# A change to a kernel

A Trainium2 kernel in Tile. Each change is traced through the code before it is run; then its result is given, and at the end why.

## The inputs

From the reference program:

~~~python
kernel_name = 'mk_macaron_d1_jaxref_r4_628b62'
_drawn_inputs = setup_inputs
def setup_inputs(seed: int=0):
    np.random.seed(seed)
    _w = jnp.asarray
    def _L0_attn_setup():
        import jax, jax.numpy as jnp
        import numpy as np
        N_HEAD = 16
        EPS = 1e-05
        ROPE_BASE = 10000.0
        key = jax.random.key(seed)
        ks = jax.random.split(key, 6)
        B, T, C = (2, 512, 256)
        s = 0.02
        return {'x': jax.random.normal(ks[0], (B, T, C), dtype=jnp.float32), 'wq': jax.random.normal(ks[1], (C, C), dtype=jnp.float32) * s, 'wk': jax.random.normal(ks[2], (C, C), dtype=jnp.float32) * s, 'wv': jax.random.normal(ks[3], (C, C), dtype=jnp.float32) * s, 'wproj': jax.random.normal(ks[4], (C, C), dtype=jnp.float32) * s, 'g_rms': jnp.ones((C // N_HEAD,), dtype=jnp.float32)}
    _L0_attn_in = _L0_attn_setup()
    def _L0_ffn_setup():
        import jax, jax.numpy as jnp
        import numpy as np
        D_MODEL = 256
        EXPERT_DIM = 1024
        N_EXPERTS = 8
        CAP_FACTOR = 0.5
        key = jax.random.key(seed)
        ks = jax.random.split(key, 7)
        inp = {'input': jax.random.normal(ks[0], (4, 1024, D_MODEL), dtype=jnp.float32), 'w_switch': jax.random.normal(ks[1], (D_MODEL, N_EXPERTS), dtype=jnp.float32) * 0.02, 'b_switch': jnp.zeros((N_EXPERTS,), jnp.float32), 'w1': jax.random.normal(ks[2], (N_EXPERTS, D_MODEL, EXPERT_DIM), dtype=jnp.float32) * 0.02, 'b1': jnp.zeros((N_EXPERTS, EXPERT_DIM), jnp.float32), 'w2': jax.random.normal(ks[3], (N_EXPERTS, EXPERT_DIM, D_MODEL), dtype=jnp.float32) * 0.02, 'b2': jnp.zeros((N_EXPERTS, D_MODEL), jnp.float32)}
        return inp
    _L0_ffn_in = _L0_ffn_setup()
    _d = {'L0_attn_x': _L0_attn_in['x'], 'L0_attn_wq': _L0_attn_in['wq'], 'L0_attn_wk': _L0_attn_in['wk'], 'L0_attn_wv': _L0_attn_in['wv'], 'L0_attn_wproj': _L0_attn_in['wproj'], 'L0_attn_g_rms': _L0_attn_in['g_rms'], 'L0_ffn_w_switch': _L0_ffn_in['w_switch'], 'L0_ffn_b_switch': _L0_ffn_in['b_switch'], 'L0_ffn_w1': _L0_ffn_in['w1'], 'L0_ffn_b1': _L0_ffn_in['b1'], 'L0_ffn_w2': _L0_ffn_in['w2'], 'L0_ffn_b2': _L0_ffn_in['b2']}
    _x0 = _d['L0_attn_x']
    _d['L0_attn_x'] = jax.random.normal(jax.random.fold_in(jax.random.key(seed), 1), (8, 1024, 256), dtype=_x0.dtype)
    del _x0
    return _d
def setup_inputs(seed=0):
    import zlib
    import numpy as np
    out = dict(_drawn_inputs(seed))
    spreads = {'L0_attn_g_rms': (1.0, 0.6),
     'L0_ffn_b_switch': (0.0, 0.1),
     'L0_ffn_b1': (0.0, 0.1),
     'L0_ffn_b2': (0.0, 0.1)}
    factors = {'L0_attn_wq': 4.119, 'L0_attn_wk': 4.151, 'L0_attn_wv': 2.873}
    for name, (base, spread) in spreads.items():
        noise = np.random.default_rng([zlib.crc32(name.encode()), seed]).standard_normal(out[name].shape)
        drawn = base * np.exp(spread * noise) if base else spread * noise
        out[name] = jnp.asarray(drawn.astype(out[name].dtype))
    for name, factor in factors.items():
        out[name] = (out[name] * factor).astype(out[name].dtype)
    return out
~~~

## The kernel

This version passes the check below. Parts that the changes do not touch are left out, as marked.

~~~python
from itertools import chain
import concourse.bass as bass
import concourse.tile as tile
from concourse import mybir
from concourse.masks import make_identity
F32 = mybir.dt.float32
F32R = mybir.dt.float32r
F16 = mybir.dt.float16
BF16 = mybir.dt.bfloat16
I32 = mybir.dt.int32
U32 = mybir.dt.uint32
AF = mybir.ActivationFunctionType
ALU = mybir.AluOpType
AX = mybir.AxisListType
PSUM = bass.MemoryType.PSUM
DRAM = bass.MemoryType.DRAM
P = 128
B = 8
T = 1024
D = 256
NTOK = B * T
NT = T // P
E = 8
HID = 1024
NJ = HID // P
CAP = NTOK // (2 * E)
NST = CAP // P
NSLOT = E * NST
EPS = 1e-5
BIG = 1.0e5
NH = 16
HD = 16
VH = HD + 1
CG = 32
NG = NH * CG // P
# ... lines 36 to 42 stand in the diff
    for _ in steps:
        pass
def staggered(gens, every):
    gens = list(gens)
    live, n = [], 0
    while gens or live:
        if gens and (n % every == 0 or not live):
            live.append(gens.pop(0))
        for g in list(live):
            try:
                next(g)
# ... lines 54 to 57 left out
class Block:
    def __init__(self, nc, tc, a, ctx):
        self.nc, self.tc, self.a = nc, tc, a
        self.cp = ctx.enter_context(tc.tile_pool(name="const", bufs=1))
        self.dp = ctx.enter_context(tc.tile_pool(name="dram", bufs=1, space=DRAM))
        self.constants()
    def constants(self):
        nc, cp, a = self.nc, self.cp, self.a
        nc.scalar.preload_act_table_set("natural_log_exp_and_others")
        self.ident = cp.tile([P, P], F32, name="ident")
        make_identity(nc, self.ident)
        self.ones = cp.tile([P, P], BF16, name="ones")
        nc.vector.memset(self.ones, 1.0)
        self.tri = cp.tile([P, P], BF16, name="tri")
        nc.vector.memset(self.tri, 1.0)
        nc.gpsimd.affine_select(
            self.tri, self.tri, pattern=[[1, P]], compare_op=ALU.is_ge,
            fill=0.0, base=0, channel_multiplier=-1,
        )
        ii = cp.tile([P, P], I32, name="ii")
        nc.gpsimd.iota(ii, pattern=[[1, P]], base=0, channel_multiplier=0)
        self.iota = cp.tile([P, P], BF16, name="iota")
        nc.vector.tensor_copy(self.iota, ii)
        self.iota32 = cp.tile([P, NSLOT], F32, name="iota32")
        nc.vector.tensor_copy(self.iota32, ii[:, :NSLOT])
        self.tidx = cp.tile([P, B * NT], F32, name="tidx")
        nc.vector.tensor_scalar(self.tidx, ii[:, : B * NT], 1.0, None, ALU.add)
        self.down = cp.tile([P, NT, E], F32, name="down")
        self.base = cp.tile([P, NT, E], F32, name="base")
# ... lines 87 to 96 left out
        self.bsw = cp.tile([P, E], F32, name="bsw")
# ... lines 98 to 115 left out
    def ln_stats(self, pool, x, n, tag, res):
        nc = self.nc
        st = pool.tile([P, n, 6], F32, tag=tag + "st", name=tag + "st")
        mv = pool.tile([P, n, 2], F32, tag=tag + "mv", name=tag + "mv")
        for i in range(n):
            nc.vector.bn_stats(st[:, i], x[:, i])
            nc.vector.bn_aggr(mv[:, i], st[:, i])
            if i % 4 == 3 and i + 1 < n:
                yield
        ve = pool.tile([P, n], F32, tag=tag + "ve", name=tag + "ve")
        nc.vector.tensor_scalar(ve, mv[:, :, 1], EPS, None, ALU.add)
        y = self.rsqrt_start(pool, ve, [P, n], tag)
        yield
        self.rsqrt_end(pool, ve, y, [P, n], tag)
        res.extend((mv, y))
    def shift(self, pool, mv, rs, n, tag):
        nb = pool.tile([P, n], F32, tag=tag + "nb", name=tag + "nb")
        self.nc.vector.scalar_tensor_tensor(nb, mv[:, :, 0], -1.0, rs, ALU.mult, ALU.mult)
        return nb
    def normalize_act(self, out, x, nb, rs, i):
        self.nc.scalar.activation(
            out, x[:, i], AF.Identity, scale=rs[:, i : i + 1], bias=nb[:, i : i + 1]
        )
    def normalize(self, out, x, mv, rs, i):
        return self.nc.vector.tensor_scalar(
            out, x[:, i], mv[:, i, 0:1], rs[:, i : i + 1], ALU.subtract, ALU.mult
        )
    def split(self, hi, lo, src, busy=False):
        if busy:
            self.nc.vector.tensor_copy(hi, src)
        else:
            self.nc.scalar.copy(hi, src)
        self.nc.vector.tensor_tensor(lo, src, hi.bitcast(F32), ALU.subtract)
    def mm3(self, out, lhs, rhs, start, stop):
        (lh, ll), (rh, rl) = lhs, rhs
        mm = self.nc.tensor.matmul
        mm(out, lh, rh, start=start, stop=False)
        mm(out, lh, rl, start=False, stop=False)
        mm(out, ll, rh, start=False, stop=stop)
    def route_begin(self, pool):
        self.runc = pool.tile([P, E], F32, name="runc")
        self.acc = pool.tile([P, 2 * NSLOT], F32, name="acc")
        self.route_reset()
# ... lines 159 to 175 stand in the diff
            for k in range(2):
                for c in range(2):
                    o = (2 * k + c) * CG
                    nc.tensor.matmul(
                        pl[o : o + CG], self.wsw[:, c], xt[:, c, k], start=True, stop=True, skip_group_check=True
# ... lines 181 to 187 stand in the diff
                    self.normalize(xn[:, k], x8, mv, rs, pair * 2 + k)
                else:
                    self.normalize_act(xn[:, k], x8, nb, rs, pair * 2 + k)
            yield
            pt = psp.tile([P, 2, 2, P], F32, tag=tags[0], name="rt")
            for k in range(2):
                for c in range(2):
                    nc.tensor.transpose(pt[:, c, k], xn[:, k, c * P : (c + 1) * P], self.ident)
            xt = pool.tile([P, 2, 2, P], F32, tag="rxT", name="rxT", bufs=2 + self.rb // 4)
            copy(xt, pt)
            yield
            if before:
                logits(*before)
# ... lines 201 to 288 stand in the diff
    def route_end(self, pool):
        nc = self.nc
        f = pool.tile([P, NSLOT], F32, tag="idxf", name="idxf")
        nc.vector.tensor_scalar(f, self.acc[:, :NSLOT], float(P), float(-P), ALU.mult, ALU.add)
        nc.vector.tensor_tensor(f, f, self.acc[:, NSLOT:], ALU.add)
        rd = pool.tile([P, NSLOT], U32, tag="rd", name="rd")
        nc.vector.tensor_scalar(rd, f, 0.0, None, ALU.max)
        nc.vector.tensor_scalar(self.acc[:, :NSLOT], self.acc[:, :NSLOT], 0.5, BIG, ALU.is_lt, ALU.mult)
        wr = pool.tile([P, NSLOT], U32, tag="wr", name="wr")
        nc.vector.tensor_tensor(f, f, self.acc[:, :NSLOT], ALU.add)
        nc.vector.tensor_copy(wr, f)
        return rd, wr
    def route_all(self, src, dst, width=4, begin=None):
        nc, tc = self.nc, self.tc
        self.rb = 2 * width
        with tc.tile_pool(name="ra", bufs=width, reuse_waits="tile") as pool, tc.tile_pool(name="rap", bufs=4, space=PSUM, reuse_waits="tile") as psp:
            def group(g):
# ... lines 306 to 312 stand in the diff
    def weights(self, e):
        nc, a, pool = self.nc, self.a, self.wx
        w1 = pool.tile([P, 2, HID], F32, tag="w1", name="w1", bufs=1)
        nc.sync.dma_start(w1, a["w1"][e].rearrange("(c p) h -> p c h", p=P))
        w2 = pool.tile([P, NJ, D], F32, tag="w2", name="w2", bufs=1)
        nc.sync.dma_start(w2, a["w2"][e].rearrange("(j p) d -> p j d", p=P))
        yield
        w1h = pool.tile([P, 2, HID], F32R, tag="w1h", name="w1h", bufs=2)
        w1l = pool.tile([P, 2, HID], F32R, tag="w1l", name="w1l", bufs=2)
        w2h = pool.tile([P, NJ, D], F32R, tag="w2h", name="w2h", bufs=2)
        w2l = pool.tile([P, NJ, D], F32R, tag="w2l", name="w2l", bufs=2)
        self.w[e] = w1h, w1l, w2h, w2l
        for c in range(2):
            for f in range(2):
                s = slice(f * HID // 2, (f + 1) * HID // 2)
                self.split(w1h[:, c, s], w1l[:, c, s], w1[:, c, s])
                yield
        for f in range(4):
            s = slice(f * NJ // 4, (f + 1) * NJ // 4)
            self.split(w2h[:, s], w2l[:, s], w2[:, s])
            yield
    def rows(self, pool, psp, src, rd, e):
        nc = self.nc
        xg = pool.tile([P, NST, D], F32, tag="xg", name="xg", bufs=2)
        for s in range(NST):
            k = e * NST + s
            ins = nc.gpsimd.indirect_dma_start(
                out=xg[:, s], out_offset=None, in_=src,
# ... lines 341 to 343 left out
            if e == 1:
                self.tc.add_manual_dep(
                    ins.ins, self.first,
                    mybir.DependencyInfo(mybir.DependencyClass.Sync, mybir.DependencyReason.DATA), reason="rows of expert 0 first",
# ... lines 348 to 350 left out
        yield from self.ln_stats(pool, xg, NST, "e", stats)
        mv, rs = stats
# ... lines 353 to 359 left out
        xh = pool.tile([P, 2, NST, P], F32R, tag="xh", name="xh", bufs=2)
        xl = pool.tile([P, 2, NST, P], F32R, tag="xl", name="xl", bufs=2)
        for c in range(2):
            pt = psp.tile([P, NST, P], F32, tag="t", name="et", bufs=1)
# ... lines 364 to 379 left out
    def experts(self, src, dst, rd, wr, begin=None):
        nc, tc = self.nc, self.tc
        with tc.tile_pool(name="ex", bufs=2, reuse_waits="tile") as pool, \
                tc.tile_pool(name="exp", bufs=2, space=PSUM, reuse_waits="tile") as psp:
# ... lines 384 to 387 left out
            def second(e, j, h, py):
                w2h, w2l = self.w[e][2:]
                hh, hl = h
                for s in range(NST):
                    ss = slice(s * P, (s + 1) * P)
# ... lines 393 to 409 left out
                if e == E - 1:
                    before, *mid, last = writes[-NST - 1 :]
                    sync = mybir.DependencyInfo(mybir.DependencyClass.Sync, mybir.DependencyReason.DATA)
                    for m, ins in enumerate(mid[1:]):
                        for o in mid[: m + 1]:
                            tc.declare_no_dep(ins, o, reason="different rows")
                        tc.add_manual_dep(ins, before.name, sync, reason="rows of the experts before")
                    for ins in mid:
                        tc.add_manual_dep(last, ins.name, sync, reason="readers wait for the last")
            for e in range(E):
                fill = iter(())
                if e + 1 < E:
                    fill = chain(self.weights(e + 1), self.rows(pool, psp, src, rd, e + 1))
                (w1h, w1l, _, _), (xh, xl, _) = self.w[e], self.x[e]
                py = [psp.tile([P, 2, D], F32, tag=f"y{z}", name=f"py{z}", bufs=2) for z in range(2)]
                for j in range(NJ):
# ... lines 426 to 436 left out
                    wait.append((e, j, (hh, hl), py))
                    if len(wait) > 2:
                        second(*wait.pop(0))
                    for _ in range(3):
                        next(fill, None)
                run(fill)
            for w in wait:
                second(*w)
    def attn_constants(self, cp):
# ... lines 446 to 453 left out
        nc.vector.tensor_tensor(same, g, gc, ALU.is_equal)
# ... lines 455 to 459 left out
        with self.tc.tile_pool(name="wload", bufs=1, reuse_waits="tile") as wp:
            self.rc, self.rs = self.rope_tables(cp, wp, gc, "f")
# ... lines 462 to 465 left out
            self.split(self.wqh, self.wql, w)
            self.split(self.wph, self.wpl, wo)
    def rope_tables(self, cp, tmp, g, tag):
        nc = self.nc
        tab = tmp.tile([P, 2, NT, HD], F32, name="tab" + tag)
        nc.sync.dma_start(tab, self.a["rope"].rearrange("s (t p) d -> p s t d", p=P))
        rc = cp.tile([P, NT, HD], F32, name="rc" + tag)
        rs = cp.tile([P, NT, HD], F32, name="rs" + tag)
        nc.vector.tensor_tensor(rc, tab[:, 0], g.unsqueeze(1).to_broadcast([P, NT, HD]), ALU.mult)
        for h in range(2):
            o = slice(h * HD // 2, (h + 1) * HD // 2)
            i = slice((1 - h) * HD // 2, (2 - h) * HD // 2)
            nc.vector.tensor_tensor(
                rs[:, :, o], tab[:, 1, :, o], g[:, i].unsqueeze(1).to_broadcast([P, NT, HD // 2]), ALU.mult
            )
# ... lines 481 to 487 stand in the diff
        vt = vtt[:, :, : NH * VH].rearrange("p t (h w) -> p t h w", w=VH)
# ... lines 489 to 511 stand in the diff
                if k == 0:
                    yield
        x4s, xT, rs = {}, {}, {}
        def front(pair):
            half, o = pair // 2, pair % 2 * 2
            if o == 0:
                x4 = pool.tile([P, 4, D], F32, tag="ax4", name="ax4", bufs=1)
                t0 = b * T + half * 4 * P
                nc.sync.dma_start(x4, src[t0 : t0 + 4 * P, :].rearrange("(t p) d -> p t d", p=P))
# ... lines 521 to 531 stand in the diff
            yield
            pt = psw.tile([P, 2, 2, P], F32, tag="w", name="apt")
            for k in range(2):
                for c in range(2):
                    nc.tensor.transpose(pt[:, c, k], xn[:, k, c * P : (c + 1) * P], self.ident)
# ... lines 537 to 543 stand in the diff
            xh, xl = xT.pop(pair)
            ss = pool.tile([P, 2, 32], F32, tag="ss", name="ss")
            rots = []
            for k in range(2):
                i = pair * 2 + k
                pqk = psw.tile([P, 512], F32, tag="w", name="pqk")
                for c in range(2):
                    self.mm3(pqk, (xh[:, c, k], xl[:, c, k]),
                             (self.wqh[:, c, :512], self.wql[:, c, :512]), c == 0, c == 1)
                yield
# ... lines 554 to 556 left out
                rot = pool.tile([P, 32, HD], F32, tag="rot", name="rot", bufs=2)
                nc.vector.tensor_tensor(
                    rot, pqk.rearrange("p (h d) -> p h d", d=HD),
                    self.rc[:, i].unsqueeze(1).to_broadcast([P, 32, HD]), ALU.mult,
                )
                sw = pool.tile([P, 32, 2, HD // 2], F32, tag="sw", name="sw", bufs=1)
                nc.vector.tensor_tensor(
                    sw, u[:, :, ::-1],
                    self.rs[:, i].rearrange("p (two d) -> p two d", two=2).unsqueeze(1).to_broadcast([P, 32, 2, 8]),
                    ALU.mult,
                )
                pv = psw.tile([P, D], F32, tag="w", name="pv")
                for c in range(2):
                    self.mm3(pv, (xh[:, c, k], xl[:, c, k]),
                             (self.wqh[:, c, 512:], self.wql[:, c, 512:]), c == 0, c == 1)
                yield
                nc.vector.tensor_tensor(rot, rot, sw.rearrange("p h two d -> p h (two d)"), ALU.add)
                nc.vector.tensor_reduce(
# ... lines 575 to 589 stand in the diff
        ps = [pss.tile([P, 512], F32, tag="s", name="ps") for _ in range(2)]
        for k in range(2):
            r = slice(k * 64, k * 64 + 64)
            nc.tensor.matmul(
                ps[k], qkT[r, 8 + q, kt * P : (kt + 1) * P], qkT[r, q, n * 512 : (n + 1) * 512],
                start=True, stop=True,
            )
        for k in range(2):
            nc.scalar.activation(p[:, k], ps[k], AF.Exp, scale=0.25 / (QS * QS))
        return p
    def products(self, pv, b, g, kt, ps):
        vt = self.qkv[b][1]
        for j in range(GH):
            h = g * GH + j
            self.nc.tensor.matmul(
# ... lines 605 to 637 stand in the diff
            nc.sync.dma_start(xr, src[t0 : t0 + 2 * P, :].rearrange("(t p) d -> p t d", p=P))
            pt = psw.tile([P, 2, 2, P], F32, tag="w", name="ypt")
            for k in range(2):
                for c in range(2):
                    nc.tensor.transpose(
                        pt[:, c, k], x8[:, pair * 2 + k, c * P : (c + 1) * P], self.ident
                    )
            yield
            yh = pool.tile([P, 2, 2, P], F32R, tag="axh", name="yh", bufs=2)
            yl = pool.tile([P, 2, 2, P], F32R, tag="axl", name="yl", bufs=2)
            self.split(yh, yl, pt, busy)
            yield
            po = psw.tile([P, 2, D], F32, tag="w", name="po")
# ... lines 651 to 706 stand in the diff
        nc = self.nc
        fb = pool.tile([P, 1], BF16, name="flagb")
        nc.vector.tensor_scalar(fb, self.fine, -1.0, 1.0, ALU.mult, ALU.add)
        fi = pool.tile([1, 1], I32, name="flagi")
        with self.pool("flp", space=PSUM) as psp:
            ps = psp.tile([1, 1], F32, name="flagp")
            nc.tensor.matmul(ps, fb, self.ones[:, :1], start=True, stop=True)
            nc.vector.tensor_copy(fi, ps)
        return nc.values_load(fi[:, :], min_val=0, max_val=P)
    def attn_general(self, src, dst):
        nc, tc = self.nc, self.tc
        with tc.For_i(0, NTOK, T) as t0:
            with tc.tile_pool(name="gt", bufs=2) as pool, tc.tile_pool(name="gk", bufs=1) as keep, \
                    tc.tile_pool(name="gs", bufs=2, space=PSUM) as pss, \
                    tc.tile_pool(name="gw", bufs=4, space=PSUM) as psw:
                rct, rst = self.rope_tables(keep, keep, self.g, "g")
                x8 = keep.tile([P, NT, D], F32, name="gx8")
                nc.sync.dma_start(x8, src[bass.ds(t0, T), :].rearrange("(t p) d -> p t d", p=P))
                stats = []
                run(self.ln_stats(keep, x8, NT, "g", stats))
                mv, rs = stats
                qk = keep.tile([P, NT, 32, HD], F32, name="gqk")
                v = keep.tile([P, NT, D], F32, name="gv")
                for i in range(NT):
                    xn = pool.tile([P, D], F32, tag="gxn", name="gxn")
                    nc.vector.tensor_scalar(
                        xn, x8[:, i], mv[:, i, 0:1], rs[:, i : i + 1], ALU.subtract, ALU.mult
                    )
                    pt = psw.tile([P, 2, P], F32, tag="w", name="gpt")
                    for c in range(2):
                        nc.tensor.transpose(pt[:, c], xn[:, c * P : (c + 1) * P], self.ident)
                    xh = pool.tile([P, 2, P], F32R, tag="gxh", name="gxh")
                    xl = pool.tile([P, 2, P], F32R, tag="gxl", name="gxl")
                    self.split(xh, xl, pt)
                    pqk = psw.tile([P, 32, HD], F32, tag="w", name="gpqk")
                    pv = psw.tile([P, D], F32, tag="w", name="gpv")
                    for c in range(2):
                        self.mm3(pqk.rearrange("p h d -> p (h d)"), (xh[:, c], xl[:, c]),
# ... lines 745 to 751 left out
                    ss = pool.tile([P, 32], F32, tag="gss", name="gss")
# ... lines 753 to 768 left out
                y8 = keep.tile([P, NT, D], F32, name="gy8")
                for h in range(NH):
                    qT = pool.tile([HD, 2, T], F32, tag="gqT", name="gqT")
                    for z in range(2):
                        for f in range(2):
                            pt = psw.tile([HD, 4, P], F32, tag="w", name="gqt")
# ... lines 775 to 777 left out
                    for i in range(NT):
                        ps = pss.tile([P, T], F32, tag="s", name="gps")
# ... lines 780 to 789 left out
                        nc.scalar.activation(
                            p, ps, AF.Exp, bias=nm, scale=0.25 / (QS * QS), accum_out=den
                        )
                        pT = pool.tile([P, NT, P], F32, tag="gpT", name="gpT")
                        for f in range(2):
                            pt = psw.tile([P, 4, P], F32, tag="w", name="gpp")
                            for k in range(4):
                                nc.tensor.transpose(pt[:, k], p[:, (f * 4 + k) * P : (f * 4 + k + 1) * P], self.ident)
                            nc.scalar.copy(pT[:, f * 4 : f * 4 + 4], pt)
                        py = psw.tile([P, HD], F32, tag="w", name="gpy")
# ... lines 800 to 803 left out
                        nc.vector.reciprocal(den, den)
                        nc.vector.tensor_scalar(y8[:, i, h * HD : (h + 1) * HD], py, den, None, ALU.mult)
                for i in range(NT):
                    pt = psw.tile([P, 2, P], F32, tag="w", name="gyt")
                    for c in range(2):
                        nc.tensor.transpose(pt[:, c], y8[:, i, c * P : (c + 1) * P], self.ident)
                    yh = pool.tile([P, 2, P], F32R, tag="gxh", name="gyh")
                    yl = pool.tile([P, 2, P], F32R, tag="gxl", name="gyl")
                    self.split(yh, yl, pt)
                    po = psw.tile([P, D], F32, tag="w", name="gpo")
                    for c in range(2):
                        self.mm3(po, (yh[:, c], yl[:, c]), (self.wph[:, c], self.wpl[:, c]), c == 0, c == 1)
                    nc.vector.tensor_tensor(x8[:, i], po, x8[:, i], ALU.add)
                nc.sync.dma_start(dst[bass.ds(t0, T), :].rearrange("(t p) d -> p t d", p=P), x8)
    def pool(self, name, bufs=1, **kw):
        return self.tc.tile_pool(name=name, bufs=bufs, reuse_waits="tile", **kw)
    def whole(self):
        a = self.a
        x1 = self.dp.tile([NTOK, D], F32, name="x1")
        x2 = self.dp.tile([NTOK, D], F32, name="x2")
        with self.pool("ac") as ac, self.pool("ix") as ix:
            self.route_begin(ix)
            with self.pool("wx") as wx:
                self.route_all(a["x"], x1, begin=lambda: self.experts_begin(wx))
                self.experts(a["x"], x1, *self.route_end(ix), lambda: self.attn_constants(ac))
            self.route_reset()
            with self.pool("ay") as ay:
# ... lines 831 to 837 stand in the diff
            with self.tc.If(bad > 0):
                self.attn_general(x1, x2)
                self.route_reset()
                with self.pool("wx") as wx:
                    self.route_all(x2, a["out"], 2, begin=lambda: self.experts_begin(wx))
                    self.experts(x2, a["out"], *self.route_end(ix))
def kernel(**inputs):
    from contextlib import ExitStack
    import ml_dtypes
    import numpy as np
    import concourse.bacc as bacc
    from concourse.bass_utils import run_bass_kernel_spmd
# ... lines 850 to 852 left out
    angle = np.outer(np.arange(T, dtype=f32), freq)
    cos = np.cos(angle).astype(ml_dtypes.bfloat16).astype(f32)
    sin = np.sin(angle).astype(ml_dtypes.bfloat16).astype(f32)
    host = {
        "x": x["x"].reshape(NTOK, D),
        "wqkvT": np.concatenate([x["wq"].T, x["wk"].T, x["wv"].T], axis=1),
        "wprojT": x["wproj"].T,
# ... lines 860 to 864 left out
        "b1T": x["b1"].reshape(E * HID // P, P).T,
# ... lines 866 to 870 left out
    for name, v in host.items():
        arrays[f"in_{name}"] = v = np.ascontiguousarray(v)
        a[name] = nc.dram_tensor(f"in_{name}", v.shape, mybir.dt.from_np(v.dtype), kind="ExternalInput").ap()
# ... lines 874 to 879 left out
~~~

## The check

Each version is built for the chip and then run in the instruction-level simulator with its race detector on. The run must end, and the outputs must be finite and agree with the reference within bounds. A version can fail by a data race, a semaphore race, a deadlock, NaN or inf, wrong values, a read of memory that it has not written, or a refusal by the build. The simulator fills memory that was never written with NaN and refuses most reads of bytes that still belong to an earlier tile. Tile gives a tile its slot at its first write; tiles of one tag take their slots in the order in which the code first writes them, while other ready work may be reordered; a deadlock over slots is found when the kernel is built. The race detector takes semaphore waits and drains, with what follows from them, as order. Queue order serves between TensorE's matmuls and transposes, except in the row-tile case below; on another engine it does not order a compute instruction's write after an earlier compute instruction's read, whatever the distance. It also counts as data races, when nothing orders them, two engines on one PSUM bank and 32-partition quadrant, reads included; two matmuls from different row tiles of one tiling mode into one bank and quadrant; and two Pool instructions in which different Q7 cores both read or both write the same 16 partitions, the cores being counted from each operand's start partition. A wait on an engine's compute instruction covers its earlier compute instructions. Most reads of SBUF or PSUM bytes last written under another tensor's name are refused, padding included.

## Change 1, to the kernel above

~~~diff
--- before.py
+++ after.py
@@ -36,7 +36,12 @@
 GH = NH // NG
 QS = 64.0
 G_MAX = 4.0
-FILL = 85
+PREP = 48
+PREP_HALF = 24
+OUT = 6
+ROUTE = 24
+GAP = 8
+LATE = 10
 STAG = 6
 LAG = 2
 def run(steps):
@@ -159,17 +164,17 @@
     def route_reset(self):
         self.nc.vector.memset(self.runc, 0.0)
         self.nc.vector.memset(self.acc, 0.0)
-    def route_group(self, pool, psp, tags, g, x8, xd, dst, busy=False):
-        nc = self.nc
+    def route_group(self, pool, psp, tags, t0, x8, xd, dst, busy=False):
+        nc, nt = self.nc, x8.shape[1]
         res = []
-        yield from self.ln_stats(pool, x8, NT, "r", res)
+        yield from self.ln_stats(pool, x8, nt, "r", res)
         mv, rs = res
-        nb = self.shift(pool, mv, rs, NT, "r")
-        sc = pool.tile([P, 2, NT], F32, tag="rsc", name="rsc")
+        nb = self.shift(pool, mv, rs, nt, "r")
+        sc = pool.tile([P, 2, nt], F32, tag="rsc", name="rsc")
         nc.vector.tensor_scalar(sc[:, 0], rs, 0.5, 1.0, ALU.mult, ALU.add)
         nc.vector.tensor_scalar(sc[:, 1], nb, 0.5, None, ALU.mult)
         yield
-        lT = pool.tile([P, NT // 2, P], F32, tag="lT", name="lT", bufs=self.rb // 2)
+        lT = pool.tile([P, nt // 2, P], F32, tag="lT", name="lT", bufs=self.rb // 2)
         copy = nc.vector.tensor_copy if busy else nc.scalar.copy
         def logits(pair, xt):
             pl = psp.tile([P, P], F32, tag=tags[1], name="rl")
@@ -181,7 +186,7 @@
                     )
             copy(lT[:, pair], pl)
         before = None
-        for pair in range(NT // 2):
+        for pair in range(nt // 2):
             xn = pool.tile([P, 2, D], F32, tag="axn", name="rxn", bufs=self.rb)
             for k in range(2):
                 if busy:
@@ -201,88 +206,88 @@
             before = pair, xt
         yield
         logits(*before)
-        for i in range(NT):
+        for i in range(nt):
             eng = nc.vector if busy else nc.gpsimd
             eng.tensor_scalar(xd[:, i], x8[:, i], sc[:, 0, i : i + 1], sc[:, 1, i : i + 1], ALU.mult, ALU.add)
             if i % 2 == 1:
                 yield
-        nc.sync.dma_start(dst[g * T : (g + 1) * T, :].rearrange("(t p) d -> p t d", p=P), xd)
-        plt = psp.tile([P, NT // 2, P], F32, tag=tags[0], name="rlt")
-        for pair in range(NT // 2):
+        nc.sync.dma_start(dst[t0 * P : (t0 + nt) * P, :].rearrange("(t p) d -> p t d", p=P), xd)
+        plt = psp.tile([P, nt // 2, P], F32, tag=tags[0], name="rlt")
+        for pair in range(nt // 2):
             nc.tensor.transpose(plt[:, pair], lT[:, pair], self.ident)
         yield
-        lg = pool.tile([P, NT, E], F32, tag="lg", name="lg")
+        lg = pool.tile([P, nt, E], F32, tag="lg", name="lg")
         nc.vector.tensor_reduce(
             lg.rearrange("p (t k) e -> p t k e", k=2),
             plt.rearrange("p t (k c e) -> p t k e c", k=2, c=2)[:, :, :, :E], AX.X, ALU.add,
         )
-        nc.vector.tensor_tensor(lg, lg, self.bsw.unsqueeze(1).to_broadcast([P, NT, E]), ALU.add)
-        mx = pool.tile([P, NT], F32, tag="mx", name="mx")
+        nc.vector.tensor_tensor(lg, lg, self.bsw.unsqueeze(1).to_broadcast([P, nt, E]), ALU.add)
+        mx = pool.tile([P, nt], F32, tag="mx", name="mx")
         nc.vector.tensor_reduce(mx, lg, AX.X, ALU.max)
-        cand = pool.tile([P, NT, E], F32, tag="cand", name="cand")
-        nc.vector.tensor_tensor(cand, lg, mx.unsqueeze(2).to_broadcast([P, NT, E]), ALU.is_equal)
-        nc.vector.tensor_tensor(cand, cand, self.down, ALU.mult)
-        mc = pool.tile([P, NT], F32, tag="mc", name="mc")
+        cand = pool.tile([P, nt, E], F32, tag="cand", name="cand")
+        nc.vector.tensor_tensor(cand, lg, mx.unsqueeze(2).to_broadcast([P, nt, E]), ALU.is_equal)
+        nc.vector.tensor_tensor(cand, cand, self.down[:, :nt], ALU.mult)
+        mc = pool.tile([P, nt], F32, tag="mc", name="mc")
         nc.vector.tensor_reduce(mc, cand, AX.X, ALU.max)
-        oh = pool.tile([P, NT, E], BF16, tag="oh", name="oh")
-        nc.vector.tensor_tensor(oh, cand, mc.unsqueeze(2).to_broadcast([P, NT, E]), ALU.is_equal)
+        oh = pool.tile([P, nt, E], BF16, tag="oh", name="oh")
+        nc.vector.tensor_tensor(oh, cand, mc.unsqueeze(2).to_broadcast([P, nt, E]), ALU.is_equal)
         yield
         if busy:
             yield
         pp = psp.tile([P, 512], F32, tag=tags[1], name="rp")
-        ppv = pp[:, : NT * E].rearrange("p (t e) -> p t e", e=E)
+        ppv = pp[:, : nt * E].rearrange("p (t e) -> p t e", e=E)
         nc.tensor.matmul(ppv, self.tri, oh, start=True, stop=False, skip_group_check=True)
-        for j in range(NT - 1):
+        for j in range(nt - 1):
             nc.tensor.matmul(
                 ppv[:, j + 1 :], self.ones,
-                oh[:, j : j + 1].to_broadcast([P, NT - 1 - j, E]),
-                start=False, stop=(j == NT - 2), skip_group_check=True,
+                oh[:, j : j + 1].to_broadcast([P, nt - 1 - j, E]),
+                start=False, stop=(j == nt - 2), skip_group_check=True,
             )
-        pq = pp[:, NT * E : NT * E + E]
-        for j in range(NT):
+        pq = pp[:, nt * E : nt * E + E]
+        for j in range(nt):
             nc.tensor.matmul(
-                pq, self.ones, oh[:, j], start=False, stop=(j == NT - 1), skip_group_check=True
+                pq, self.ones, oh[:, j], start=False, stop=(j == nt - 1), skip_group_check=True
             )
         yield
-        pos = pool.tile([P, NT, E], F32, tag="pos", name="pos")
-        nc.vector.tensor_tensor(pos, ppv, self.runc.unsqueeze(1).to_broadcast([P, NT, E]), ALU.add)
+        pos = pool.tile([P, nt, E], F32, tag="pos", name="pos")
+        nc.vector.tensor_tensor(pos, ppv, self.runc.unsqueeze(1).to_broadcast([P, nt, E]), ALU.add)
         nc.vector.tensor_tensor(self.runc, pq, self.runc, ALU.add)
-        over = pool.tile([P, NT, E], F32, tag="over", name="over")
+        over = pool.tile([P, nt, E], F32, tag="over", name="over")
         nc.vector.tensor_scalar(over, pos, float(CAP), BIG, ALU.is_gt, ALU.mult)
-        nc.vector.tensor_tensor(pos, pos, self.base, ALU.add)
+        nc.vector.tensor_tensor(pos, pos, self.base[:, :nt], ALU.add)
         nc.vector.tensor_tensor(pos, pos, over, ALU.add)
         nc.vector.tensor_tensor(pos, pos, oh, ALU.mult)
-        sl = pool.tile([P, NT], I32, tag="sl", name="sl")
+        sl = pool.tile([P, nt], I32, tag="sl", name="sl")
         with nc.allow_low_precision(reason="sums of one integer and zeros"):
             nc.vector.tensor_reduce(sl, pos, AX.X, ALU.add)
-        s2 = pool.tile([P, 2, NT], I32, tag="s2", name="s2")
+        s2 = pool.tile([P, 2, nt], I32, tag="s2", name="s2")
         nc.vector.tensor_scalar(s2[:, 0], sl, 7, None, ALU.logical_shift_right)
         nc.vector.tensor_scalar(s2[:, 1], sl, P - 1, None, ALU.bitwise_and)
-        sf = pool.tile([P, 2, NT], F32, tag="sf", name="sf")
+        sf = pool.tile([P, 2, nt], F32, tag="sf", name="sf")
         nc.vector.tensor_copy(sf, s2)
         yield
-        hi = pool.tile([P, NT, NSLOT], F32, tag="hi", name="hi", bufs=min(2, self.rb // 2))
+        hi = pool.tile([P, nt, NSLOT], F32, tag="hi", name="hi", bufs=min(2, self.rb // 2))
         nc.vector.tensor_tensor(
-            hi, self.iota32.unsqueeze(1).to_broadcast([P, NT, NSLOT]),
-            sf[:, 0].unsqueeze(2).to_broadcast([P, NT, NSLOT]), ALU.is_equal,
+            hi, self.iota32.unsqueeze(1).to_broadcast([P, nt, NSLOT]),
+            sf[:, 0].unsqueeze(2).to_broadcast([P, nt, NSLOT]), ALU.is_equal,
         )
-        r = pool.tile([P, NT, 2, NSLOT], BF16, tag="rr", name="rr", bufs=min(2, self.rb // 2))
+        r = pool.tile([P, nt, 2, NSLOT], BF16, tag="rr", name="rr", bufs=min(2, self.rb // 2))
         nc.vector.tensor_tensor(
             r[:, :, 0], hi,
-            self.tidx[:, g * NT : (g + 1) * NT].unsqueeze(2).to_broadcast([P, NT, NSLOT]), ALU.mult,
+            self.tidx[:, t0 : t0 + nt].unsqueeze(2).to_broadcast([P, nt, NSLOT]), ALU.mult,
         )
         nc.vector.tensor_scalar(r[:, :, 1], hi, self.pidx, None, ALU.mult)
-        lo = pool.tile([P, NT, P], BF16, tag="lo", name="lo", bufs=min(2, self.rb // 2))
-        for i in range(NT):
+        lo = pool.tile([P, nt, P], BF16, tag="lo", name="lo", bufs=min(2, self.rb // 2))
+        for i in range(nt):
             nc.vector.tensor_scalar(lo[:, i], self.iota, sf[:, 1, i : i + 1], None, ALU.is_equal)
         yield
         if busy:
             yield
             yield
         pa = psp.tile([P, 2 * NSLOT], F32, tag=tags[1], name="ra")
-        for i in range(NT):
+        for i in range(nt):
             nc.tensor.matmul(
-                pa, lo[:, i], r[:, i].rearrange("p a b -> p (a b)"), start=(i == 0), stop=(i == NT - 1)
+                pa, lo[:, i], r[:, i].rearrange("p a b -> p (a b)"), start=(i == 0), stop=(i == nt - 1)
             )
         yield
         nc.vector.tensor_tensor(self.acc, pa, self.acc, ALU.add)
@@ -306,7 +311,7 @@
                 x8 = pool.tile([P, NT, D], F32, tag="x8", name="x8", bufs=width + 2)
                 nc.sync.dma_start(x8, src[g * T : (g + 1) * T, :].rearrange("(t p) d -> p t d", p=P))
                 yield
-                yield from self.route_group(pool, psp, ("t", "l"), g, x8, x8, dst)
+                yield from self.route_group(pool, psp, ("t", "l"), g * NT, x8, x8, dst)
             for n in staggered([group(g) for g in range(B)], STAG):
                 if n == 8 and begin:
                     begin()
@@ -481,7 +486,7 @@
         nc.vector.tensor_scalar(rc, rc, QS, None, ALU.mult)
         nc.vector.tensor_scalar(rs, rs, QS, None, ALU.mult)
         return rc, rs
-    def attn_prep(self, pool, psw, b, src, busy=True):
+    def attn_prep(self, pool, psw, b, src, first):
         nc = self.nc
         qkT = pool.tile([P, 16, T], F16, tag="qkT", name="qkT", bufs=2)
         vtt = pool.tile([P, NT, NH * VH + CG - VH], F32, tag="vt", name="vt", bufs=2)
@@ -489,23 +494,24 @@
         nc.gpsimd.memset(vt[:, :, :, HD], 1.0)
         nc.gpsimd.memset(vtt[:, :, NH * VH :], 0.0)
         self.qkv[b] = qkT, vtt
-        copy = nc.vector.tensor_copy if busy else nc.scalar.copy
-        def tail(i0, rots, ss):
+        def copy(pair, out, x):
+            (nc.scalar.copy if pair < first else nc.vector.tensor_copy)(out, x)
+        def tail(pair, rots, ss):
             nc.vector.tensor_scalar(ss, ss, 1.0 / HD, EPS, ALU.mult, ALU.add)
             rq = self.rsqrt_start(pool, ss, [P, 2, 32], "q")
             yield
             self.rsqrt_end(pool, ss, rq, [P, 2, 32], "q")
             for k in range(2):
-                i = i0 + k
+                i = pair * 2 + k
                 rot = rots[k]
                 nc.vector.tensor_tensor(rot, rot, rq[:, k].unsqueeze(2).to_broadcast([P, 32, HD]), ALU.mult)
                 st = pool.tile([P, 32, 4, HD], F16, tag="stk", name="stk", bufs=2)
-                copy(st[:, :, 0], rot)
+                copy(pair, st[:, :, 0], rot)
                 nc.vector.tensor_tensor(st[:, :, 1], rot, st[:, :, 0], ALU.subtract)
                 yield
                 nc.vector.tensor_copy(st[:, :NH, 2], st[:, :NH, 1])
                 nc.vector.tensor_copy(st[:, :NH, 3], st[:, :NH, 0])
-                copy(st[:, NH:, 2:], st[:, NH:, :2])
+                copy(pair, st[:, NH:, 2:], st[:, NH:, :2])
                 nc.sync.dma_start_transpose(
                     qkT[:, :, i * P : (i + 1) * P], st.rearrange("p h s d -> p (h s d)")
                 )
@@ -521,11 +527,11 @@
                 yield
                 res = []
                 yield from self.ln_stats(pool, x4, 4, "a", res)
-                x4s[half] = x4, *res, None if busy else self.shift(pool, *res, 4, "a")
+                x4s[half] = x4, *res, self.shift(pool, *res, 4, "a") if pair < first else None
             x4, mv, rstd, nb = x4s[half]
             xn = pool.tile([P, 2, D], F32, tag="axn", name="axn", bufs=2)
             for k in range(2):
-                if busy:
+                if pair >= first:
                     self.normalize(xn[:, k], x4, mv, rstd, o + k)
                 else:
                     self.normalize_act(xn[:, k], x4, nb, rstd, o + k)
@@ -537,7 +543,7 @@
             yield
             xh = pool.tile([P, 2, 2, P], F32R, tag="axh", name="axh", bufs=2)
             xl = pool.tile([P, 2, 2, P], F32R, tag="axl", name="axl", bufs=2)
-            self.split(xh, xl, pt, busy)
+            self.split(xh, xl, pt, pair >= first)
             xT[pair] = xh, xl
             yield
         def mid(pair):
@@ -575,15 +581,15 @@
                     ss[:, k], sq.rearrange("p (h d) -> p h d", d=HD), AX.X, ALU.add
                 )
                 rots.append(rot)
-                copy(vt[:, i, :, :HD], pv.rearrange("p (h d) -> p h d", d=HD))
+                copy(pair, vt[:, i, :, :HD], pv.rearrange("p (h d) -> p h d", d=HD))
             rs[pair] = rots, ss
         yield from front(0)
         for pair in range(NT // 2):
             yield from mid(pair)
             if pair + 1 < NT // 2:
                 yield from front(pair + 1)
-            yield from tail(pair * 2, *rs.pop(pair))
-    def scores(self, pool, pss, b, g, kt, j, n):
+            yield from tail(pair, *rs.pop(pair))
+    def scores(self, pool, pss, b, g, n, kt, j):
         nc = self.nc
         qkT, q = self.qkv[b][0], g * GH // 2 + j
         p = pool.tile([P, 2, 512], F32, tag="p", name="p", bufs=8)
@@ -605,33 +611,32 @@
                 pv[j * CG : (j + 1) * CG], vt[:, kt, h * VH : h * VH + CG], ps[j // 2][:, j % 2],
                 start=(kt == 0), stop=(kt == NT - 1), skip_group_check=True,
             )
-    def group_end(self, pool, psw, b, g, pvs):
-        nc = self.nc
-        if g == 0:
+    def group_end(self, pool, psw, b, g, n, pv):
+        nc = self.nc
+        if g == n == 0:
             self.y8[b] = self.ay.tile([P, NT, NH, HD], F32, tag="y8", name="y8", bufs=2)
         y8 = self.y8[b]
-        for n, pv in enumerate(pvs):
-            yT = pool.tile([P, 512], F32, tag="yT", name="yT", bufs=2)
-            nc.vector.tensor_copy(yT, pv)
-            yield
-            pt = psw.tile([P, 4, GH, CG], F32, tag="w", name="gpt")
-            for k in range(4):
-                nc.tensor.transpose(
-                    pt[:, k].rearrange("p j c -> p (j c)"), yT[:, k * P : (k + 1) * P], self.ident
-                )
-            yield
-            rec = pool.tile([P, 4, GH], F32, tag="rec", name="rec")
-            nc.vector.reciprocal(rec, pt[:, :, :, HD])
-            nc.vector.tensor_tensor(
-                y8[:, n * 4 : n * 4 + 4, g * GH : (g + 1) * GH], pt[:, :, :, :HD],
-                rec.unsqueeze(3).to_broadcast([P, 4, GH, HD]), ALU.mult,
+        yT = pool.tile([P, 512], F32, tag="yT", name="yT", bufs=2)
+        nc.vector.tensor_copy(yT, pv)
+        yield
+        pt = psw.tile([P, 4, GH, CG], F32, tag="w", name="gpt")
+        for k in range(4):
+            nc.tensor.transpose(
+                pt[:, k].rearrange("p j c -> p (j c)"), yT[:, k * P : (k + 1) * P], self.ident
             )
-            yield
-    def attn_out(self, pool, psw, b, src, dst, route, busy=True):
+        yield
+        rec = pool.tile([P, 4, GH], F32, tag="rec", name="rec")
+        nc.vector.reciprocal(rec, pt[:, :, :, HD])
+        nc.vector.tensor_tensor(
+            y8[:, n * 4 : n * 4 + 4, g * GH : (g + 1) * GH], pt[:, :, :, :HD],
+            rec.unsqueeze(3).to_broadcast([P, 4, GH, HD]), ALU.mult,
+        )
+        yield
+    def attn_out(self, pool, psw, b, n, src, dst, route, busy=True):
         nc = self.nc
         y8 = self.y8[b]
         x8 = y8.rearrange("p t h d -> p t (h d)")
-        for pair in range(NT // 2):
+        for pair in range(n * NT // 4, (n + 1) * NT // 4):
             ts = slice(pair * 2, pair * 2 + 2)
             t0 = b * T + pair * 2 * P
             xr = pool.tile([P, 2, D], F32, tag="xr", name="xr", bufs=2)
@@ -651,56 +656,77 @@
             for k in range(2):
                 for c in range(2):
                     (lh, ll), (rh, rl) = (yh[:, c, k], yl[:, c, k]), (self.wph[:, c], self.wpl[:, c])
-                    for n, (l, r) in enumerate(((lh, rh), (lh, rl), (ll, rh))):
-                        nc.tensor.matmul(po[:, k], l, r, start=(k == 0 and c == 0 and n == 0),
-                                         stop=(c == 1 and n == 2), skip_group_check=True)
+                    for m, (l, r) in enumerate(((lh, rh), (lh, rl), (ll, rh))):
+                        nc.tensor.matmul(po[:, k], l, r, start=(k == 0 and c == 0 and m == 0),
+                                         stop=(c == 1 and m == 2), skip_group_check=True)
             yield
             nc.vector.tensor_tensor(x8[:, ts], po, xr, ALU.add)
-        nc.sync.dma_start(dst[b * T : (b + 1) * T, :].rearrange("(t p) d -> p t d", p=P), x8)
-        yield from self.route_group(pool, psw, ("w", "w"), b, x8, x8, route, busy)
+        ts = slice(n * NT // 2, (n + 1) * NT // 2)
+        rows = slice((b * NT + ts.start) * P, (b * NT + ts.stop) * P)
+        nc.sync.dma_start(dst[rows, :].rearrange("(t p) d -> p t d", p=P), x8[:, ts])
+        if b == B - 1:
+            yield from self.route_group(pool, psw, ("w", "w"), b * NT + ts.start, x8[:, ts], x8[:, ts], route, busy)
+        elif n == 1:
+            yield from self.route_group(pool, psw, ("w", "w"), b * NT, x8, x8, route, busy)
     def attention(self, src, dst, route, ay):
         tc = self.tc
         self.rb = 2
         with tc.tile_pool(name="at", bufs=2, reuse_waits="tile") as pool, \
                 tc.tile_pool(name="as", bufs=4, space=PSUM, reuse_waits="tile") as pss, \
-                tc.tile_pool(name="av", bufs=1, space=PSUM, reuse_waits="tile") as psv, \
+                tc.tile_pool(name="av", bufs=2, space=PSUM, reuse_waits="tile") as psv, \
                 tc.tile_pool(name="aw", bufs=2, space=PSUM, reuse_waits="tile") as psw:
             self.qkv, self.y8, self.ay = {}, {}, ay
-            run(self.attn_prep(pool, psw, 0, src, False))
-            outs = [self.attn_out(pool, psw, b, src, dst, route) for b in range(B - 1)]
-            steps = [(b, g, kt) for b in range(B) for g in range(NG) for kt in range(NT)]
+            prep = self.attn_prep(pool, psw, 0, src, 2)
+            for _ in range(PREP_HALF):
+                next(prep)
+            steps = []
+            for b in range(B):
+                for n in range(2):
+                    for g in range(0, NG, 2):
+                        jobs = [(b, g, n), (b, g + 1, n)]
+                        if b == n == g == 0:
+                            steps += [(*j, k + i) for k in (0, NT // 2) for j in jobs for i in range(NT // 2)]
+                        else:
+                            steps += [(*j, k) for j in jobs for k in range(NT)]
+            per = 4 * NG * NT
+            fills = [(prep, PREP - PREP_HALF, 0, 2 * NT)]
+            for b in range(B):
+                t = b * per
+                if b + 1 < B:
+                    fills.append((self.attn_prep(pool, psw, b + 1, src, 0), PREP, t + (2 * NT if b == 0 else 0), t + per - GAP))
+                for n in range(2):
+                    if b + n < B:
+                        u = t + (n + 1) * per // 2 + LATE
+                        k = OUT + (ROUTE if n or b == B - 1 else 0)
+                        fills.append((self.attn_out(pool, psw, b, n, src, dst, route), k, u, u + per // 2 - LATE - GAP))
             with tc.manual_schedule(engines={mybir.EngineType.PE}):
-                self.pipeline(pool, pss, psv, psw, src, steps, outs)
-    def pipeline(self, pool, pss, psv, psw, src, steps, outs):
-        n, per = len(steps), NG * NT * GH
-        ps = {}
-        fill, ends, used = iter(()), [], 0
-        for s in range(n * GH + LAG):
-            m, b = s % per, s // per
-            i, j = divmod(s, GH)
-            if i < n:
-                if m == LAG + 2:
-                    fill = chain(*([outs[b - 1]] if b else []),
-                                 *([self.attn_prep(pool, psw, b + 1, src)] if (b + 1) * per < n * GH else []))
-                    used = 0
-                if m == 0:
-                    run(fill)
-                ps[s] = self.scores(pool, pss, *steps[i], j % 2, j // 2)
-            i, k = divmod(s - LAG, GH)
-            if i >= 0:
-                if steps[i][2] == k == 0:
-                    pv = [psv.tile([P, 512], F32, tag=f"pv{z}", name=f"pv{z}") for z in range(2)]
-                if k % 2:
-                    self.products(pv[k // 2], *steps[i], [ps.pop(s - LAG - 1), ps.pop(s - LAG)])
-                if k == GH - 1:
-                    if steps[i][2] == NT - 1:
-                        ends.append(self.group_end(pool, psw, *steps[i][:2], pv))
+                self.pipeline(pool, pss, psv, psw, steps, fills)
+    def pipeline(self, pool, pss, psv, psw, steps, fills):
+        ps, pv, ends = {}, {}, []
+        done = [0] * len(fills)
+        for s in range(2 * len(steps) + LAG):
+            if s < 2 * len(steps):
+                for i, (gen, k, t0, t1) in enumerate(fills):
+                    if s >= t1 and done[i] >= 0:
+                        nn=sum(1 for _ in gen); print('CNT',i,k,done[i],nn)
+                        done[i] = -1
+                ps[s] = self.scores(pool, pss, *steps[s // 2], s % 2)
+            if s >= LAG and s % 2:
+                b, g, n, kt = steps[(s - LAG) // 2]
+                if kt == 0:
+                    pv[g] = psv.tile([P, 512], F32, tag="pv", name="pv")
+                self.products(pv[g], b, g, kt, [ps.pop(s - LAG - 1), ps.pop(s - LAG)])
+                if kt == NT - 1:
+                    ends.append(self.group_end(pool, psw, b, g, n, pv.pop(g)))
             if ends and next(ends[0], ends) is ends:
                 ends.pop(0)
-            want = FILL * (m - LAG - 2) // (per - 4 * GH - LAG - 2)
-            while used < want and m >= LAG + 2 and m % 2 == 0:
-                next(fill, None)
-                used += 1
+            if s % 2 == 0:
+                for i, (gen, k, t0, t1) in enumerate(fills):
+                    if t0 <= s < t1:
+                        want = -(-k * (s + 2 - t0) // (t1 - t0))
+                        while 0 <= done[i] < want:
+                            next(gen, None)
+                            done[i] += 1
         for e in ends:
             run(e)
     def bad_flag(self, pool):
@@ -831,7 +857,7 @@
                 self.attention(x1, x2, a["out"], ay)
                 with self.pool("wx") as wx:
                     with self.pool("ao", 2) as ao, self.pool("aop", 4, space=PSUM) as aop:
-                        run(self.attn_out(ao, aop, B - 1, x1, x2, a["out"], False))
+                        run(self.attn_out(ao, aop, B - 1, 1, x1, x2, a["out"], False))
                         self.experts_begin(wx)
                     self.experts(x2, a["out"], *self.route_end(ix))
             bad = self.bad_flag(ac)
~~~

### Trace

1. The hunks in order.
 - Constants: `FILL` goes; `PREP = 48`, `PREP_HALF = 24`, `OUT`, `ROUTE`, `GAP`, `LATE` come.
 - `route_group`: takes `t0` in tiles and `nt = x8.shape[1]` in place of `g` and `NT`; slices `down`, `base`, `tidx`.
 - `route_all`: passes `g * NT`.
 - `attn_prep`: `first` replaces `busy`, chosen per pair; `tail` takes `pair`.
 - `scores`: arguments reordered to `n, kt, j`.
 - `group_end`: one `n` and one `pv` per call.
 - `attn_out`: half a batch per call; DMA of half of `y8`; routing at `n == 1`, or per half for the last batch.
 - `attention`: pool `av` from bufs 1 to 2, `prep` advanced by hand, `steps` and `fills` lists.
 - `pipeline`: rewritten around `fills`, with a `print`.
 - `whole`: the tail call takes `n = 1`.

2. PSUM. Is the bank count still legal? Old: `as` 4, `av` tags `pv0` and `pv1` at 1 each, `aw` 2, total 8. New: `as` 4, one tag `pv` at 2, `aw` 2, total 8. Each tile is [P, 512] F32 or less, one 2 KiB bank. It fits.

3. `route_group` with `nt = 8`: `t0 = g * NT`, so `dst[t0 * P : (t0 + nt) * P]` is `g*1024 : (g+1)*1024`, as before, and `tidx[:, t0 : t0 + nt]` is unchanged. With `nt = 4` (batch 7): `ppv` takes 32 columns, `pq` columns 32 to 39, and `start=True` only on the first matmul in the bank. The skill's PSUM page says that such a first matmul clears the whole bank's bits, so `pq`'s first write overwrites. The values hold.

4. `scores` and `steps`. A step is `(b, g, n, kt)`; the call passes `*steps[s // 2], s % 2`, matching `b, g, n, kt, j`. `NG = 16*32/128 = 4`; a batch has 2*4*8 = 64 steps, so 128 values of `s`; `per = 4*4*8 = 128` agrees. `products` at odd `s` pops `s - 3` and `s - 2`; at s = 3 that is 0 and 1, both of step (3-2)//2 = 0. Consistent.

5. `group_end` against `attn_out`. The last first-half group of a batch ends at step 31, at s = t + 65. Its generator runs once per `s` and writes `y8` at s = t + 67. `attn_out` with n = 0 starts at `u` = t + 64 + 10 = t + 74. The write is traced before the read. For n = 1 the write is at t + 131 and the start at t + 138. Tag `y8` has 2 slots; batch b's reads end by t + 184, and batch b + 2's first write comes after t + 256. Closed.

6. Do the fills, now interleaved, close a cycle over the tag `axh` (2 slots, shared by `axh` and `yh`), given PE's manual order? The order to look at is `axh(p)`, `yh(q)`, `yh(q+1)`, with `mid(p)` traced afterwards. For n = 0 the two `yh` writes fall 24 values of `s` apart (6 calls over 46). `axh(p)` lives at most 8 prep calls, 20 values of `s` at 48 calls over 120. Both do not fit inside it. For n = 1, `yh` is written at local s = 10 and 16, while `axh(0)` is prep's fifth call, at s = 10, after the first `yh`; by s = 16 the first `po` has been traced. No cycle appears.

7. `run` became `sum(1 for _ in gen)` with a `print`. This drains the generator equally. It is clutter, not a fault.

8. Now the first batch. `attention` runs `for _ in range(PREP_HALF): next(prep)` before the pipeline, so 24 yields. How far does that reach? The yields of `attn_prep`, counted:
 - `front` of an even pair: one after the DMA, one in `ln_stats` (n = 4, so `i + 1 < n` is false at i = 3 and only the yield after `rsqrt_start` remains), then after the normalisation, after the transposes, after the split: 5. An odd pair: 3.
 - `mid`: two per `k`, 4 in all from the printed lines.
 - `tail`: one after `rsqrt_start`, one per `k`, one under `if k == 0`: 4.
 Total: 5+3+5+3 + 16 + 16 = 48, which equals `PREP`, so the omitted lines 554 to 556 evidently add none.

9. The order is `front(0)`, then per pair `mid(pair)`, `front(pair + 1)`, `tail(pair)`. Running totals: `front(0)` 5, `mid(0)` 9, `front(1)` 12, `tail(0)` 16, `mid(1)` 20, `front(2)` 25, `tail(1)` 29. After 24 calls the generator rests in `front(2)`, just after its transposes. `tail(1)` has not begun.

10. What is in `qkT` then? Only `tail` writes it, by `nc.sync.dma_start_transpose(qkT[:, :, i * P : (i + 1) * P], ...)` with `i = pair * 2 + k`. `tail(0)` has traced i = 0; its i = 1 transpose comes before the next yield, that of `mid(1)`, so it too is traced. Columns 0 to 255 are written and 256 to 1023 are not.

11. What does s = 0 read? `steps[0]` is (0, 0, 0, 0). `scores` issues `qkT[r, 8 + q, kt * P : (kt + 1) * P]`, columns 0 to 127, written; and `qkT[r, q, n * 512 : (n + 1) * 512]`, columns 0 to 511. Columns 256 to 511 have no writer yet.

12. Could the fills rescue it within s = 0? In `pipeline`, `ps[s] = self.scores(...)` stands before the `if s % 2 == 0` block that calls `next(gen)`. At s = 0 that block wants ceil(24*2/16) = 3 calls, reaching yield 27, still inside `tail(1)` before any completed i = 3 transpose. Its writes of columns 256 to 511 are traced after the matmul, so the tracked dependency is a write after a read: the DMA waits for the matmul. Reordering cannot put the write first.
 s = 1 reads the same range. At s = 2 three more calls reach yield 30, after the third `scores`. So the first three `scores` calls all read unwritten columns; the old code ran the whole prep beforehand.

13. What do those bytes hold? It is batch 0, so no earlier `qkT` filled this slot. Pool `at` opens after `wx`, `ra` and `ex` have closed, and `qkT` takes 2 * 32 KiB per partition, so the bytes probably belonged to expert or routing tiles. Either they still carry another tile's name, and the read is refused, or they were never written and hold the NaN fill. The exact addresses are not visible. Both are a read of bytes that the tile has not written.

14. Weighing. Banks, indices, `y8` slots and the `axh` tag close in steps 2 to 6, so no build failure is expected before the run. The certain fault on every schedule is the read of `qkT` columns 256 to 511 at s = 0, since `PREP_HALF = 24` stops before `tail(1)`. It should be met as a read of memory not written by this tile.

Verdict before the run: it reads memory that it has not written, or goes out of bounds (chance of passing: 4 in 100).

### Result

The version read memory that it had not written, or went out of bounds.

~~~text
RuntimeError: Attempt to read data for sbuf tensor qkT_4082 (id: 631) accessed memory that's potentially conflicting with
  - w1h_3219 (line 325, 
~~~

## Trying a fix

Steps 9 to 12 of the trace found this fault. The message, which is cut, has the read of `qkT_4082` meet bytes that belong to `w1h_3219`, allocated at line 325. `tail(1)` needs 30 calls to trace its last transpose, and `PREP_HALF = 24` gives fewer.

~~~diff
--- before.py
+++ after.py
@@ -38,5 +38,5 @@
 G_MAX = 4.0
 PREP = 48
-PREP_HALF = 24
+PREP_HALF = 30
 OUT = 6
 ROUTE = 24
~~~

Call 30 leaves the last yield of `tail(1)`, traces the transpose of i = 3 and stops in `mid(2)`. Columns 0 to 511 then have writers before s = 0, which covers keys 0 to 3. The other 18 calls end by s = 14, and the drain at s = 16 traces the transpose of i = 7 before key tile 4 is read. Slots shared with batch 0's preparation meet no `attn_out`. A later fault hidden by this one remains the main risk. Chance of passing: 84 in 100.

The patched version passed the check.

The run confirms that 30 calls before the pipeline suffice; the patched version was not run on a chip. It cures the fault: the writes of query columns 256 to 511 now come before the first score. It gives up six calls' worth of batch 0's preparation inside the pipeline; 24 of 48 calls there become 18. The other place is the loop `for _ in range(PREP_HALF)`, whose bound alone could be raised. The count takes lines 554 to 556, left out, to hold no yield.

## Why change 1 failed

The check refuses most reads of SBUF or PSUM bytes that were last written under another tensor's name, and the read of this matmul operand is one of them. A write traced after a read waits for that read, so no reordering could have mended this. The kernel before the change ran `run(self.attn_prep(pool, psw, 0, src, False))` to its end before any score was traced. By the code, a chip would also be harmed (not run): stale weight bytes would enter the scores.

The trace in hindsight. The forecast was right, and by the real cause. Steps 9 to 12 decided it: they hold, and the patched version passed with the count that follows from them.

Step 6 is false for some fills: "48 calls over 120" is 48 over 104 for the prep of batch 1, which starts at `2 * NT` = 16 and ends at 120. Eight calls then take about 17 values of s. "6 calls over 46" is 30 over 46 for the last batch, whose `k` adds `ROUTE`, but no prep runs beside that fill. So its conclusion stands.

Step 8 rested on left-out lines for `mid`; the printed yields sum to 48, the value of `PREP`. Step 13 left the old owner open between stale and never written bytes; the result settles it as stale.

To carry over. When a producer generator that ran to its end is advanced by a fixed number of calls, count for each consumer the calls that must come before it is traced: one more than the yields that stand before the last write it reads. Count the consumer's whole range: here the 512 query columns, not only the 128 key columns.
